# A change to a kernel

A Trainium2 kernel in raw Bass for eight cores. Each change is traced through the code before it is run; then its result is given, and at the end why.

## The inputs

The reference program's inputs, by name, type and shape, before any split over the cores:

~~~text
L0_attn_hidden_states: float32 [2, 1024, 256]
L0_attn_Wq: float32 [256, 256]
L0_attn_Wk: float32 [256, 64]
L0_attn_Wv: float32 [256, 64]
L0_attn_Wo: float32 [256, 256]
L0_ffn_w1: float32 [704, 256]
L0_ffn_w2: float32 [704, 256]
L0_ffn_w3: float32 [256, 704]
L1_attn_wq: float32 [2048, 256]
L1_attn_wk: float32 [512, 256]
L1_attn_wv: float32 [512, 256]
L1_attn_wo: float32 [256, 2048]
L1_ffn_w1: float32 [1024, 256]
L1_ffn_b1: float32 [1024]
L1_ffn_w2: float32 [256, 1024]
L1_ffn_b2: float32 [256]
~~~

## The kernel

This version passes the check below. Parts that the changes do not touch are left out, as marked.

~~~python
from contextlib import ExitStack
import numpy as np
import concourse.bass as bass
from concourse import mybir
F32 = mybir.dt.float32
F16 = mybir.dt.float16
U32 = mybir.dt.uint32
ALU = mybir.AluOpType
ACT = mybir.ActivationFunctionType
AX = mybir.AxisListType
CORES = 8
P = 128
B, S, DM = 2, 1024, 256
# ... lines 14 to 16 left out
SO = WIN + OWN
# ... lines 18 to 21 left out
NOWN = OWN // P
GROUPS = ((0, WIN + P), (WIN + P, SO))
# ... lines 24 to 27 left out
KC = DM // P
# ... lines 29 to 36 left out
MT = [(g, j, i) for g in range(NG) for j in range(KV0) for i in range(GQC[g] // P)]
# ... lines 38 to 40 left out
QTILES = -(-SO // P)
# ... lines 42 to 44 left out
NF0 = len(FC0)
# ... lines 46 to 48 left out
NQB = P // QB
# ... lines 50 to 52 left out
NU = NOWN * GP1
NR = KV1 * D1
F1 = 1024
NF1 = F1 // P
NPAIR = NF1 // 2
U_PIECES = 8
# ... lines 59 to 61 left out
def build(nc, x_in, cos0, sin0, cos1, sin1, ident, pick, mask, wqkv0, wo0, w1, w2, w3,
          wq1, wk1, wv1, wo1, f1w1, f1b1, f1w2, f1b2, out):
    ctx = ExitStack()
    with ctx:
        def sb(name, shape, dt=F32):
            return ctx.enter_context(nc.sbuf_tensor(name, shape, dt))
        def sem(name):
            return ctx.enter_context(nc.semaphore(name))
        psum = ctx.enter_context(nc.psum_tensor("psum", [P, 8, BANK], F32))
        def bank(i):
            return psum[:, i, :]
        def bank16(i):
            return psum[:, i, :].bitcast(F16)
        def shared(name, words):
            area = sb(name, [P, words])
            def part():
# ... lines 78 to 85 left out
            return part
        id32 = sb("id32", [P, P])
# ... lines 88 to 95 left out
        wo0_s = sb("wo0_s", [P, KV0, DM])
# ... lines 97 to 99 left out
        wo1_s = sb("wo1_s", [P, H1 * D1 // P, DM])
        t1 = sb("t1", [P, KC, F0], F16)
        t2 = sb("t2", [P, KC, F0], F16)
        t3 = sb("t3", [P, NF0, DM], F16)
        u1 = sb("u1", [P, KC, F1], F16)
        u2 = sb("u2", [P, NF1, DM], F16)
        b1c = sb("b1c", [P, NF1])
        b2r = sb("b2r", [P, DM])
# ... lines 108 to 112 left out
        x = sb("x", [P, NT, DM])
        xn = sb("xn", [P, NT, DM])
# ... lines 115 to 121 left out
        xhi = sb("xhi", [P, KC, SO], F16)
        xlo = sb("xlo", [P, KC, SO], F16)
        KT1 = sb("KT1", [P, GP1, SO])
        area0 = shared("area0", 3 * NK * DM)
        cut = area0()
        xk = cut(NK * DM).rearrange("p (t d) -> p t d", t=NK)
        xkn = cut(NK * DM).rearrange("p (t d) -> p t d", t=NK)
# ... lines 129 to 162 left out
        hid1 = cut(NPAIR * 2 * P).rearrange("p (r f n) -> p r f n", r=NPAIR, f=2)
# ... lines 164 to 168 left out
        area2 = shared("area2", 2 * KC * F0 + NF0 * DM + 2 * KC * F1)
# ... lines 170 to 172 left out
        raw3 = cut(NF0 * DM)
        raw4 = cut(KC * F1)
        raw5 = cut(NF1 * DM)
# ... lines 176 to 189 left out
        wo1_loaded = sem("wo1_loaded")
# ... lines 191 to 209 left out
        xn_ready = sem("xn_ready")
        xn_moved = sem("xn_moved")
        xT_ready = sem("xT_ready")
        qkv_ready = sem("qkv_ready")
        v0_out = sem("v0_out")
        rope_mul = sem("rope_mul")
        rope_done = sem("rope_done")
        hi_done = sem("hi_done")
        lo_done = sem("lo_done")
        qa_ready = sem("qa_ready")
        qb_ready = sem("qb_ready")
        kT_ready = sem("kT_ready")
        qa_moved = sem("qa_moved")
        qb_moved = sem("qb_moved")
        kT_moved = sem("kT_moved")
        half_ready = sem("half_ready")
        half_done = sem("half_done")
        comb_done = sem("comb_done")
        max_ready = sem("max_ready")
        max_done = sem("max_done")
        mrow_ready = sem("mrow_ready")
        mrow_moved = sem("mrow_moved")
        st_ready = sem("st_ready")
        exp_done = sem("exp_done")
        pv_done = sem("pv_done")
        osum_done = sem("osum_done")
        den_ready = sem("den_ready")
        orec_done = sem("orec_done")
        o_done = sem("o_done")
        wo_ready = sem("wo_ready")
        xa_res = sem("xa_res")
        hi2_done = sem("hi2_done")
        lo2_done = sem("lo2_done")
        up_ready = sem("up_ready")
        gate_done = sem("gate_done")
        hid_done = sem("hid_done")
        hhi_done = sem("hhi_done")
# ... lines 247 to 252 stand in the diff
        xh_done = sem("xh_done")
        xo_moved = sem("xo_moved")
        pj_ready = sem("pj_ready")
        pj_read = sem("pj_read")
        pj_rot = sem("pj_rot")
        tr_ready = sem("tr_ready")
        tr_moved = sem("tr_moved")
        vp_ready = sem("vp_ready")
        vp_moved = sem("vp_moved")
        vb_placed = [sem(f"vb_placed{i}") for i in range(NT)]
        sc_ready = sem("sc_ready")
        sT_done = sem("sT_done")
        mx_done = sem("mx_done")
        mb_done = sem("mb_done")
        sub_done = sem("sub_done")
        ex_done = sem("ex_done")
        sm_done = sem("sm_done")
        sb_done = sem("sb_done")
        rc_done = sem("rc_done")
        nrm_done = sem("nrm_done")
        pT_done = sem("pT_done")
        pv1_ready = sem("pv1_ready")
        pv1_moved = sem("pv1_moved")
        op_done = sem("op_done")
        xc_res = sem("xc_res")
        block = ctx.enter_context(nc.Block())
        dve, act, pe, pool = nc.vector, nc.scalar, nc.tensor, nc.gpsimd
        MM = pe.matmul
        LN_ORDER = [(0, t) for t in range(NK)] + [(1, 0), (1, 2), (2, 0), (2, 2), (1, 1), (2, 1), (3, 0), (3, 1)]
        def ln_index(use, t):
            return LN_ORDER.index((use, t))
        def ln_stats(e, use, t):
            i = ln_index(use, t)
            rows = P if use == 0 else ROWS[t]
# ... lines 287 to 290 left out
        def ln_pow(e, use, t, n=1):
            i = ln_index(use, t)
# ... lines 293 to 295 left out
            pool.tensor_scalar(r, mv[0:rows, i:i + n, 1], EPS, None, ALU.add).then_inc(eps_added, n)
            e.wait_ge(eps_added, i + n)
            pool.tensor_tensor(r, r, mhalf[0:rows, 0:n], ALU.pow).then_inc(rstd_ready, n)
        def ln_norm(e, use, t):
            i = ln_index(use, t)
            rows = P if use == 0 else ROWS[t]
            e.wait_ge(rstd_ready, i + 1)
            if use >= 2:
                e.wait_ge(xn_moved, ln_index(use - 1, t) + 1)
            src, dst = (xk[:, t, :], xkn[:, t, :]) if use == 0 else (x[0:rows, t, :], xn[0:rows, t, :])
            dve.tensor_scalar(dst, src, mv[0:rows, i, 0:1], rstd[0:rows, i:i + 1], ALU.subtract, ALU.mult).then_inc(xn_ready, 1)
        def ln_turn(e, use, t, dst):
            rows = P if use == 0 else ROWS[t]
            src = xkn[:, t, :] if use == 0 else xn[0:rows, t, :]
            e.wait_ge(xn_ready, ln_index(use, t) + 1)
            for k in range(KC):
                last = pe.transpose(dst[:, k, :], src[:, k * P:(k + 1) * P], id32[0:rows, 0:rows])
# ... lines 313 to 337 left out
        nth = [[s[0] for s in slots[:n + 1]].count(kind) for n, (kind, _, _) in enumerate(slots)]
# ... lines 339 to 346 left out
        def query_pieces(u):
            for g, (a, b) in enumerate(GROUPS):
# ... lines 349 to 351 left out
        def exp_count(step, part=0):
            return 2 * step + part if step < SB else 2 * SB + step - SB
        def score_bank(step, part=0):
            return 4 + (2 * step + part) % 3 if step < SB else 5 + (step - SB) % 2
        def group_size(step):
            a, b = GROUPS[GJ[step // NK][0]]
            return b - a
        WO_BANK = {0: 2, 2: 3, 1: 4}
        TURN_BANK = (3, 5)
        UP_BANKS = ((4, 2), (6, 7))
        DOWN_BANK = {0: 3, 2: 4, 1: 7}
        def up_index(layer, g, f):
            return NF0 * g + f if layer == 0 else 2 * NF0 + NF1 * g + f
        def columns(layer, g):
            return GROUPS[g] if layer == 0 else (COL0[g], COL0[g] + P)
        def split_high(e, layer, g):
            a, b = columns(layer, g)
            src = bank(TURN_BANK[g] if layer == 0 else 2)[:, 0:KC * (b - a)].rearrange("p (k s) -> p k s", k=KC)
            e.wait_ge(xn_moved, ln_index(1, GTILES[g][-1]) + 1 if layer == 0 else ln_index(3, g) + 1)
            act.copy(xhi[:, :, a:b], src).then_inc(hi2_done, 1)
        def split_low(e, layer, g):
            a, b = columns(layer, g)
            src = bank(TURN_BANK[g] if layer == 0 else 2)[:, 0:KC * (b - a)].rearrange("p (k s) -> p k s", k=KC)
            e.wait_ge(hi2_done, 2 * layer + g + 1)
            dve.tensor_tensor(xlo[:, :, a:b], src, xhi[:, :, a:b], ALU.subtract).then_inc(lo2_done, 1)
        def split_hidden(e, g, f):
            engine = pool if g == 0 else dve
            a, b = GROUPS[g]
            n, size = up_index(0, g, f), FC0[f]
            h = hid[0:size, n % NFR, 0:b - a]
            e.wait_ge(hid_done, n + 1)
            engine.tensor_copy(hhi[0:size, f, a:b], h).then_inc(hhi_done, 1)
            e.wait_ge(hhi_done, n + 1)
            engine.tensor_tensor(hlo[0:size, f, a:b], h, hhi[0:size, f, a:b], ALU.subtract).then_inc(hlo_done, 1)
        def split_pair(e, t, q):
            a, b = columns(1, t)
            n = up_index(1, t, 2 * q)
            two = slice(2 * q, 2 * q + 2)
            e.wait_ge(gate_done, n + 2)
            dve.tensor_copy(hhi[:, two, a:b], hid1[:, q, :, :]).then_inc(hhi_done, 2)
# ... lines 392 to 398 stand in the diff
            return bank(PAIR_BANKS[q])[:, 0:2 * P].rearrange("p (f s) -> p f s", f=2)
        def minus_max(e, engine, u):
            e.wait_ge(mb_done, u + 1)
            if u >= 2:
                e.wait_ge(pT_done, u - 1)
            engine.tensor_tensor(sE[:, u % 2, :].rearrange("p (m c) -> p m c", c=QB),
                                 sT[:, u % 2, :].rearrange("p (m c) -> p m c", c=QB),
                                 mboth[:, u % 2, :].unsqueeze(2).to_broadcast([P, NM, QB]), ALU.subtract).then_inc(sub_done, 1)
        def normalise(e, engine, u):
            e.wait_ge(rc_done, u + 1)
            v = sE[:, u % 2, :].rearrange("p (m c) -> p m c", c=QB)
            engine.tensor_tensor(v, v, sboth[:, u % 2, :].unsqueeze(2).to_broadcast([P, NM, QB]), ALU.mult).then_inc(nrm_done, 1)
        V_ORDER = (0, 2, 1)
        VP = tuple((q, part, ev) for q in range(NQB) for part in range(2) for ev in range(2))
        def value_moves(i):
            t = V_ORDER[i]
            first = NQB * t if t < NOWN else -1
            return [(q, part, ev, first + q + part) for q, part, ev in VP
                    if q < ROWS[t] // QB and 0 <= first + q + part < NOWN * NQB]
        V_MOVES = [16 * len(value_moves(i)) for i in range(NT)]
        RAW_W = [wk1_s[:]] + [wq1_s[:, :, g * NR:(g + 1) * NR] for g in range(GP1)]
        RAW_W.insert(2, wv1_s[:])
        V_PIECE = 2
        def weight_piece(u):
            g = None if u is None else u % GP1
            return 0 if g is None else (1 if g == 0 else g + 2)
        def weight_halves(n):
            if n == 0:
                return halves0[:, :, 0, :], halves0[:, :, 1, :]
            both = RAW_W[n - 1].bitcast(F16)
            return both[:, :, 0:NR], both[:, :, NR:2 * NR]
        def weight_high(e, n):
            if n == 0:
                e.wait_ge(l1_loaded, 16 * 6)
# ... lines 433 to 440 left out
        def _(e):
# ... lines 442 to 450 left out
            loads(rawt_loaded,
                  (raw1.rearrange("p (k f) -> p k f", k=KC), w1.rearrange("(k p) f -> p k f", p=P)),
                  (raw2.rearrange("p (k f) -> p k f", k=KC), w2.rearrange("(k p) f -> p k f", p=P)),
                  (raw3.rearrange("p (k f) -> p k f", f=DM)[:, 0:5, :], w3[0:640, :].rearrange("(k p) f -> p k f", p=P)),
                  (raw3[0:64, 5 * DM:], w3[640:704, :]))
            loads(rawu_loaded,
                  (raw4.rearrange("p (k f) -> p k f", k=KC), f1w1.rearrange("(k p) f -> p k f", p=P)),
                  (raw5.rearrange("p (k f) -> p k f", f=DM), f1w2.rearrange("(k p) f -> p k f", p=P)))
# ... lines 459 to 471 left out
            loads(wo1_loaded,
                  (wo1_s[:], wo1.rearrange("(k p) f -> p k f", p=P)),
                  (b1c[:], f1b1),
                  (b2r[:], f1b2.rearrange("(a n) -> a n", a=1).to_broadcast([P, DM])))
            for i in range(NT):
# ... lines 477 to 479 left out
                for q, part, ev, b in value_moves(i):
                    quad = QB * (2 * part + ev)
# ... lines 482 to 488 left out
        def _(e):
# ... lines 490 to 492 left out
            def half(m, second, b):
                MM(bank(b), queries(m), KT[:, MT[m][1], second * BANK:(second + 1) * BANK], start=True, stop=True).then_inc(half_ready, 1)
            e.wait_ge(warm_zeroed, 1)
            def keep_warm(n, b):
                for _ in range(n):
                    MM(bank(b), warm[:, 0:P], warm[:], start=True, stop=True)
# ... lines 499 to 504 left out
            def qkv0(u):
# ... lines 506 to 511 left out
                first = 0 if u < QTILES else H0 * D0
                for k in range(KC):
                    last = MM(bank(2 + u % 2)[:, first:QKV0], xkT[:, k, u * P:(u + 1) * P], wqkv0_s[:, k, first:],
# ... lines 515 to 539 left out
            def slot(n):
# ... lines 541 to 555 left out
                elif kind == "max":
                    kv = MT[which][1]
                    for part in range(2):
                        last = MM(bank(b + part), queries(which), KT[:, kv, part * BANK:(part + 1) * BANK], start=True, stop=True)
                    last.then_inc(max_ready, 1)
                elif kind == "row":
# ... lines 562 to 566 left out
                    for i, m in enumerate(max_tiles(which)):
                        last = MM(dst[:, i * P:(i + 1) * P], mneg[:, m:m + 1], id16[:],
                                  start=True, stop=True, is_transpose=True, tile_position=(0, TW))
                    last.then_inc(mrow_ready, 1)
                else:
# ... lines 572 to 575 left out
                    MM(bank(b)[:, 0:n], pick_s[:], osum[:, 0:n], start=True, stop=True).then_inc(den_ready, 1)
            def weight_totals():
# ... lines 578 to 580 left out
                MM(bank(SUM_BANK)[:, 0:6], ones[:], wabs[:, 0:6], start=True, stop=False, skip_group_check=True)
                MM(bank(SUM_BANK)[:, 2:3], ones[:], wabs[:, 3:4], start=False, stop=True, skip_group_check=True).then_inc(sum_ready, 1)
            def scores0(step, part):
                r, kt = divmod(step, NK)
                g, j = GJ[r]
                if kt == 0 and part == 0:
                    e.wait_ge(mrow_moved, r + 1)
                used = [exp_count(n, i) for n in range(max(0, step - 2), step) for i in range(2 if n < SB else 1)
                        if score_bank(n, i) == score_bank(step, part)]
                if used:
                    e.wait_ge(exp_done, used[-1] + 1)
                first, heads = (G0 * j + 2 * part, 2) if g == 0 else (G0 * j, G0)
                q = QT[g][:, first:first + heads, :].rearrange("p h s -> p (h s)")
                MM(bank(score_bank(step, part))[:, 0:heads * group_size(step)], KT[:, j, kt * P:(kt + 1) * P], q,
                   start=True, stop=True).then_inc(st_ready, 1)
            def products(step):
# ... lines 597 to 604 left out
                for h in range(G0):
                    last = MM(psum[QD * h:QD * h + QD, 7, 0:n], V0[:, kt, GJ[r][1], :], prob0[:, step % PR, h * n:(h + 1) * n],
                              start=(kt == 0), stop=(kt == NK - 1), tile_position=(0, QD * h))
                last.then_inc(pv_done, 1)
            def out0(t, j):
                last = MM(bank(WO_BANK[t])[0:ROWS[t], 0:DM], on[:, j, COL0[t]:COL0[t] + ROWS[t]], wo0_s[:, j, :],
# ... lines 611 to 618 left out
            def up0(g, f):
                a, b = GROUPS[g]
                n, size = up_index(0, g, f), FC0[f]
# ... lines 622 to 629 left out
                for i, w in enumerate((t1, t2)):
                    for k in range(KC):
                        for part, xs in enumerate((xhi, xlo)):
                            last = MM(o[:, i, 0:b - a], w[:, k, f * P:f * P + size], xs[:, k, a:b],
                                      start=(k == 0 and part == 0), stop=(k == KC - 1 and part == 1))
                last.then_inc(up_ready, 1)
            def down0(t):
# ... lines 637 to 639 left out
                else:
                    e.wait_ge(hid_done, NF0 * (g + 1))
                for f, size in enumerate(FC0):
                    e.wait_ge(hlo_done, up_index(0, g, f) + 1)
                    for part, hs in enumerate((hhi, hlo)):
                        last = MM(bank(DOWN_BANK[t])[0:ROWS[t], 0:DM], hs[0:size, f, COL0[t]:COL0[t] + ROWS[t]], t3[0:size, f, :],
                                  start=(f == 0 and part == 0), stop=(f == NF0 - 1 and part == 1))
                last.then_inc(down_ready, 1)
# ... lines 648 to 653 left out
            def halves_product(o, t, piece):
# ... lines 655 to 657 left out
                terms = [(xs, k, w) for k in range(KC) for xs, w in ((xqhi, high), (xqhi, low), (xqlo, high))]
                for i, (xs, k, w) in enumerate(terms):
                    last = MM(o[0:rows, :], xs[:, k, cols], w[:, k, :], start=(i == 0), stop=(i == len(terms) - 1))
# ... lines 661 to 698 left out
            def turn_heads(n):
# ... lines 700 to 703 left out
                for c in range(4):
                    last = pe.transpose(bank(3)[:, c * P:c * P + rows], rot[0:rows, n % 2, c * P:(c + 1) * P], id32[0:rows, 0:rows])
# ... lines 706 to 715 left out
            def scores(u):
# ... lines 717 to 719 left out
                if u >= 2:
                    e.wait_ge(sT_done, u - 1)
# ... lines 722 to 726 left out
                MM(bank(o)[:, 0:LQ], id16[:], mask16[:, 1 if s == 0 else 0, :], start=True, stop=False, skip_group_check=True)
                for q in range(NQB):
                    for part in range(2):
                        k0 = (NQB * s + q + 1 - part) * QB
                        for ev in range(2):
                            quad = 32 * (2 * part + ev)
                            rows = slice(ev * D1, (ev + 1) * D1)
                            last = MM(psum[quad:quad + 32, o, q * P:(q + 1) * P], KT1[rows, gp, k0:k0 + QB],
                                      QT1[rows, u % 2, :, q * QB:(q + 1) * QB],
                                      start=False, stop=True, tile_position=(ev * D1, quad), skip_group_check=True)
                last.then_inc(sc_ready, 1)
            def outputs(u):
# ... lines 739 to 741 left out
                if u == 0:
                    for i in range(2):
                        e.wait_ge(vb_placed[i], V_MOVES[i])
                    e.wait_ge(hid_done, 2 * NF0)
                if u == GP1:
                    e.wait_ge(vb_placed[2], V_MOVES[2])
                e.wait_ge(pT_done, u + 1)
                for q in range(NQB):
                    o = bank(6).rearrange("p (h s) -> p h s", h=G1)[:, :, q * QB:(q + 1) * QB]
                    last = MM(o, Vb[:, NQB * s + q, gp, :],
                              PT[:, u % 2, q * P:(q + 1) * P].rearrange("p (h s) -> p h s", h=G1), start=True, stop=True)
                last.then_inc(pv1_ready, 1)
            def out1(u):
                s, gp = u // GP1, u % GP1
                e.wait_ge(pv1_moved, u + 1)
                if u == 0:
                    e.wait_ge(wo1_loaded, 16 * 3)
                    e.wait_ge(xb_res, NT)
                if u == GP1:
                    e.wait_ge(xc_res, 1)
                for h in range(G1):
                    last = MM(bank(7)[:, s * DM:(s + 1) * DM], OT1[:, u % 2, h, :], wo1_s[:, G1 * gp + h, :],
                              start=(gp == 0 and h == 0), stop=(gp == GP1 - 1 and h == G1 - 1))
                last.then_inc(op_done, 1)
            def turn1(t):
                if t:
                    e.wait_ge(lo2_done, 2 + t)
                ln_turn(e, 3, t, bank(2)[:, 0:KC * P].rearrange("p (k s) -> p k s", k=KC))
            def up1(f):
                a, b = columns(1, 0)
                if f == 0:
                    e.wait_ge(lo2_done, 3)
                    e.wait_ge(u_done, U_PIECES // 2)
                    e.wait_ge(pj_read, NPJ)
                    e.wait_ge(tr_moved, NPJ)
                if f >= len(UP1_BANKS):
                    e.wait_ge(gate_done, 2 * NF0 + f - len(UP1_BANKS) + 1)
                for k in range(KC):
                    for part, xs in enumerate((xhi, xlo)):
# ... lines 781 to 819 stand in the diff
            qkv0(1)
            turn_keys(3)
            turn_keys(4)
            qkv0(2)
            qkv0(3)
            turn_keys(5)
            for n in range(2):
                turn_qk(n)
                qkv0(n + 4)
            turn_keys(6)
            turn_keys(7)
            for n in range(2, 4):
                turn_qk(n)
                qkv0(n + 4)
            for n in range(2):
                turn_qk(n + 4)
                first_half(n)
            for n in range(2, 4):
                first_half(n)
                turn_qk(n + 4)
            first_half(4)
            keep_warm(2, 4)
            slot(0)
            slot(1)
            keep_warm(2, 4)
            for n in range(2, 8):
                slot(n)
            keep_warm(2, 4)
            weight_totals()
            for n in range(-1, 1):
                attend(n)
                slot(n + 9)
            attend(1)
            for n in range(2, 4):
                attend(n)
# ... lines 855 to 960 left out
            scores(2)
            turn_heads(5)
            project(6)
            project(7)
            scores(3)
            values(2)
            project(8)
            outputs(0)
            for n in range(6, 8):
                turn_heads(n)
                project(n + 3)
            scores(4)
            outputs(1)
            for n in range(2):
                turn_heads(n + 8)
                out1(n)
            scores(5)
            outputs(2)
            scores(6)
            turn_heads(10)
            for n in range(2, 4):
                outputs(n + 1)
                out1(n)
            scores(7)
            outputs(5)
            out1(4)
            turn1(0)
            outputs(6)
            out1(5)
            out1(6)
            up1(0)
            outputs(7)
            up1(1)
            up1(2)
# ... lines 995 to 1010 stand in the diff
            for dst, src in ((wqkv0_s[:], wqkv0.rearrange("(k p) f -> p k f", p=P)),
                             (c0[:].rearrange("p t c -> p (t c)"), cos0), (s0[:].rearrange("p t c -> p (t c)"), sin0)):
                e.dma_start(dst, src).then_inc(loaded, 16)
            sums = ((P, raw1), (P, raw2), (P, raw3[:, 0:5 * DM]), (64, raw3[0:64, 5 * DM:]), (P, raw4), (P, raw5))
            def weight_sum(n):
                rows, raw = sums[n]
                e.wait_ge(rawt_loaded if n < 4 else rawu_loaded, 64 if n < 4 else 32)
                if n == 0:
                    e.wait_ge(wzero, 1)
                else:
                    e.wait_ge(absdone, n)
                sizes = work16[0:rows, 0:raw.shape[1]] if n < 4 else (u1, u2)[n - 4][:].rearrange("p k f -> p (k f)")
                act.activation(sizes, raw, ACT.Abs, accum_out=wabs[0:rows, n:n + 1]).then_inc(absdone, 1)
            def move_keys(t):
                e.wait_ge(xn_moved, t + 1)
                act.copy(xkT[:, :, t * P:(t + 1) * P],
                         bank(t % 2)[:, 0:KC * P].rearrange("p (k s) -> p k s", k=KC)).then_inc(xT_ready, 1)
            def move_qkv(u):
                e.wait_ge(qkv_ready, u + 1)
                if u >= QR:
                    e.wait_ge(lo_done, u - QR + 1)
                ps = bank(2 + u % 2)
                h0 = 0 if u < QTILES else H0
                act.copy(qk32[:, u % QR, h0:, 8:16],
                         ps[:, h0 * D0:HD0 * D0].rearrange("p (h d) -> p h d", d=D0)[:, :, 8:16])
                act.copy(V0[:, u, :, 0:D0],
                         ps[:, HD0 * D0:QKV0].rearrange("p (h d) -> p h d", d=D0)).then_inc(v0_out, 1)
            def qk_high(u):
                e.wait_ge(rope_done, u + 1)
                e.wait_ge(v0_out, u + 1)
                if u >= QR:
                    if u - QR < QTILES:
                        e.wait_ge(qb_ready, u - QR + 1)
                    e.wait_ge(kT_ready, u - QR + 1)
# ... lines 1045 to 1068 left out
            def exps0(step):
                g = GJ[step // NK][0]
                n = (2 if g == 0 else G0) * group_size(step)
                for part in range(2 - g):
                    e.wait_ge(st_ready, exp_count(step, part) + 1)
                    if step >= PR:
                        e.wait_ge(pv_done, step - PR + 1)
                    act.activation(prob0[:, step % PR, part * n:(part + 1) * n], bank(score_bank(step, part))[:, 0:n], ACT.Exp,
                                   scale=float(D0) ** -0.5).then_inc(exp_done, 1)
            def gates(g, f):
                n, size = up_index(0, g, f), FC0[f]
                a, b = GROUPS[g]
                e.wait_ge(up_ready, n + 1)
                if n >= NFR:
                    e.wait_ge(hid_done, n - NFR + 1)
                act.activation(gate[0:size, n % NFR, 0:b - a], bank(UP_BANKS[g][f % 2])[0:size, 0:b - a], ACT.Tanh, scale=0.5
                               ).then_inc(gate_done, 1)
            def move_x(t):
                e.wait_ge(xn_moved, ln_index(2, t) + 1)
                act.copy(xqhi[:, :, COL0[t]:COL0[t] + ROWS[t]],
                         bank(2)[:, 0:KC * ROWS[t]].rearrange("p (k s) -> p k s", k=KC)).then_inc(xh_done, 1)
            def move_heads(n):
                t, u = PROJ[n]
                rows = ROWS[t]
                e.wait_ge(tr_ready, n + 1)
                src = bank(3).rearrange("p (c s) -> p c s", c=4)[:, :, 0:rows]
                if u is None:
                    act.copy(KT1[:, :, COL0[t]:COL0[t] + rows], src).then_inc(tr_moved, 1)
                else:
                    if u >= 2:
                        e.wait_ge(sc_ready, u - 1)
                    act.copy(QT1[:, u % 2, :, :], src).then_inc(tr_moved, 1)
            def move_values(i):
                rows = ROWS[V_ORDER[i]]
                e.wait_ge(vp_ready, i + 1)
                act.copy(vals[0:rows, i, :], bank(2)[0:rows, :]).then_inc(vp_moved, 1)
            def exps(u):
                e.wait_ge(sub_done, u + 1)
                act.activation(sE[:, u % 2, :], sE[:, u % 2, :], ACT.Exp, scale=float(D1) ** -0.5).then_inc(ex_done, 1)
            def move_outputs(u):
                e.wait_ge(pv1_ready, u + 1)
                if u >= 2:
                    e.wait_ge(op_done, u - 1)
                act.copy(OT1[:, u % 2, :, :], bank(6).rearrange("p (h s) -> p h s", h=G1)).then_inc(pv1_moved, 1)
            def gelus(f):
                e.wait_ge(up_ready, up_index(1, 0, f) + 1)
# ... lines 1115 to 1122 stand in the diff
            move_qkv(0)
            move_qkv(1)
            move_keys(3)
            qk_high(0)
            move_keys(4)
            for n in range(1, 3):
                move_qkv(n + 1)
                qk_high(n)
            move_qb(0)
            move_qkv(4)
            qk_high(3)
            move_keys(5)
            move_qb(1)
            move_keys(6)
            move_keys(7)
            move_qb(2)
            move_qkv(5)
            qk_high(4)
            move_qkv(6)
            weight_sum(0)
            qk_high(5)
            qk_high(6)
            move_qkv(7)
            weight_sum(1)
            qk_high(7)
            for n in range(2, 6):
                weight_sum(n)
            row(0)
            for n in range(7):
                exps0(n)
            row(1)
            exps0(7)
            exps0(8)
            weight_high(e, 0)
# ... lines 1157 to 1259 left out
        def _(e):
# ... lines 1261 to 1268 left out
            def thresholds():
                e.wait_ge(sum_ready, 1)
                for row, sign in enumerate((1.0, -1.0)):
                    dve.tensor_scalar(thr[:, row, 0:3], bank(SUM_BANK)[:, 0:3], sign * 0.5 / (DM * F0), sign * 0.5e-8, ALU.mult, ALU.add
                                      ).then_inc(thr_done, 1)
                    dve.tensor_scalar(thr[:, row, 3:5], bank(SUM_BANK)[:, 4:6], sign / (DM * F1), 0.7, ALU.mult, ALU.mult
# ... lines 1275 to 1278 left out
            def rope0(u):
# ... lines 1280 to 1299 left out
                dve.tensor_tensor(qk32[:, u % QR, h0:, 0:8], ropeA[:, h0:, :], ropeB[:, h0:, :], ALU.add).then_inc(rope_done, 1)
# ... lines 1301 to 1312 left out
            def empty(n):
                kind, which, b = slots[n]
                if kind == "half":
                    half_max(which, 1, b)
                    if which == NH - 1:
                        e.wait_ge(half_done, 2 * NH)
                        first = len(MT)
                        dve.tensor_tensor(mneg[:, 0:NH], mneg[:, first:first + NH], mneg[:, first + NH:first + 2 * NH],
# ... lines 1321 to 1326 left out
                elif kind == "out":
                    g, j = GJ[which]
                    first, end = GROUPS[g]
# ... lines 1330 to 1332 left out
                    inverse = bank(b)[:, 0:end - first]
                    dve.reciprocal(inverse, inverse).then_inc(orec_done, 1)
                    e.wait_ge(orec_done, which + 1)
                    dve.tensor_tensor(on[:, j, first:end], osum[:, 0:end - first], inverse, ALU.mult).then_inc(o_done, 1)
            def residual(use, t, src, done):
                dve.tensor_tensor(x[0:ROWS[t], t, :], src, x[0:ROWS[t], t, :], ALU.add).then_inc(done, 1)
            def hidden(g, f):
                n, size = up_index(0, g, f), FC0[f]
                a, b = GROUPS[g]
                e.wait_ge(gate_done, n + 1)
                if n >= NFR:
                    e.wait_ge(hlo_done, n - NFR + 1)
                dve.scalar_tensor_tensor(hid[0:size, n % NFR, 0:b - a], gate[0:size, n % NFR, 0:b - a], 1.0,
                                         bank(UP_BANKS[g][f % 2])[0:size, GN:GN + b - a], ALU.add, ALU.mult).then_inc(hid_done, 1)
            def after_down0(i):
                t = ORDER[i]
                e.wait_ge(down_ready, i + 1)
                rows = x[0:ROWS[t], t, :]
                dve.scalar_tensor_tensor(rows, bank(DOWN_BANK[t])[0:ROWS[t], 0:DM], 0.5, rows, ALU.mult, ALU.add).then_inc(xb_res, 1)
                e.wait_ge(xb_res, i + 1)
                ln_stats(e, 2, t)
            def after_out0(t):
# ... lines 1355 to 1357 left out
                residual(1, t, bank(WO_BANK[t])[0:ROWS[t], 0:DM], xa_res)
# ... lines 1359 to 1386 left out
            def turn_max(u):
# ... lines 1388 to 1390 left out
                dve.transpose(sT[:, u % 2, :], bank(4 + u % 2)[:, 0:LQ]).then_inc(sT_done, 1)
                e.wait_ge(sT_done, u + 1)
                dve.tensor_reduce(smax[:, u % 2, :], sT[:, u % 2, :].rearrange("p (m c) -> p m c", c=QB), AX.X, ALU.max
                                  ).then_inc(mx_done, 1)
                e.wait_ge(mx_done, u + 1)
                both_parts(mboth, smax, u, ALU.max, mb_done)
            def denominators(u):
                e.wait_ge(ex_done, u + 1)
                if u >= 2:
                    e.wait_ge(nrm_done, u - 1)
                dve.tensor_reduce(ssum[:, u % 2, :], sE[:, u % 2, :].rearrange("p (m c) -> p m c", c=QB), AX.X, ALU.add
                                  ).then_inc(sm_done, 1)
                e.wait_ge(sm_done, u + 1)
                both_parts(sboth, ssum, u, ALU.add, sb_done)
                e.wait_ge(sb_done, u + 1)
                dve.reciprocal(sboth[:, u % 2, :], sboth[:, u % 2, :]).then_inc(rc_done, 1)
            def turn_back(u):
                e.wait_ge(nrm_done, u + 1)
                if u >= 2:
                    e.wait_ge(pv1_ready, u - 1)
                dve.transpose(PT[:, u % 2, :], sE[:, u % 2, :]).then_inc(pT_done, 1)
            def after_out1(t):
                e.wait_ge(op_done, GP1 * (t + 1))
                residual(3, t, bank(7)[:, t * DM:(t + 1) * DM], xc_res)
                e.wait_ge(xc_res, t + 1)
                ln_stats(e, 3, t)
            def ternary(n):
                w, part = divmod(n, U_PIECES // 2)
                cols = slice(part * 2 * KC * F1 // U_PIECES, (part + 1) * 2 * KC * F1 // U_PIECES)
                raw = (raw4, raw5)[w][:, cols]
                if n == 0:
                    e.wait_ge(thr_done, THR_OPS)
                else:
                    e.wait_ge(u_done, n)
                dve.tensor_scalar(less16[:], raw, thr[:, 1, 3 + w:4 + w], None, ALU.is_le).then_inc(less_done, 1)
                e.wait_ge(less_done, n + 1)
                dve.scalar_tensor_tensor((u1, u2)[w][:].rearrange("p k f -> p (k f)")[:, cols], raw, thr[:, 0, 3 + w:4 + w],
# ... lines 1428 to 1433 stand in the diff
            for n in range(3):
                ln_norm(e, 0, n)
            for n in range(4, 8):
                key_stats(n)
            ln_norm(e, 0, 3)
            ln_norm(e, 0, 4)
            rope0(0)
            rope0(1)
            ln_norm(e, 0, 5)
            for n in range(2, 4):
                ln_norm(e, 0, n + 4)
                rope0(n)
            move_qa(0)
            move_k(0)
            rope0(4)
            for n in range(1, 3):
                move_qa(n)
                move_k(n)
            for n in range(3, 5):
                rope0(n + 2)
                move_k(n)
            first_half_max(0)
            rope0(7)
            for n in range(1, 3):
                move_k(n + 4)
                first_half_max(n)
            first_half_max(3)
            move_k(7)
            first_half_max(4)
            for n in range(7):
                empty(n)
            empty(8)
            thresholds()
            for n in range(9, 12):
# ... lines 1468 to 1578 left out
        def _(e):
# ... lines 1580 to 1588 left out
            ln_pow(e, 0, 2, 2)
            ln_pow(e, 0, 4, 2)
            e.wait_ge(ident_loaded, 16)
            pool.tensor_copy(id16[:], id32[:]).then_inc(id16_done, 1)
            ln_pow(e, 0, 6, 2)
            def qk_low(u):
                e.wait_ge(hi_done, u + 1)
                if u < QTILES:
                    q16 = T16[:, u % QR, 0:H0, :].rearrange("p h (r d) -> p h r d", r=4)
                    pool.tensor_tensor(q16[:, :, 1:4:2, :], qk32[:, u % QR, 0:H0, :].unsqueeze(2).to_broadcast([P, H0, 2, D0]),
                                       q16[:, :, 0:4:2, :], ALU.subtract)
                k16 = T16[:, u % QR, H0:HD0, :].rearrange("p h (r d) -> p h r d", r=4)
                pool.tensor_tensor(k16[:, :, 2:4, :], qk32[:, u % QR, H0:HD0, :].unsqueeze(2).to_broadcast([P, KV0, 2, D0]),
                                   k16[:, :, 0:2, :], ALU.subtract).then_inc(lo_done, 1)
            flat = "p k f -> p (k f)"
            pieces = ((0, P, raw1, t1[:].rearrange(flat)), (1, P, raw2, t2[:].rearrange(flat)),
                      (2, P, raw3[:, 0:5 * DM], t3[:, 0:5, :].rearrange(flat)), (2, 64, raw3[0:64, 5 * DM:], t3[0:64, 5, :]))
            def ternary(n):
                i, rows, raw, q = pieces[n]
                less = work16[0:rows, 0:raw.shape[1]]
                if n:
                    e.wait_ge(qstep, 3 * n)
                else:
                    e.wait_ge(thr_done, THR_OPS)
                pool.tensor_scalar(q, raw, thr[0:rows, 0, i:i + 1], None, ALU.is_gt).then_inc(qstep, 1)
                e.wait_ge(qstep, 3 * n + 1)
                pool.tensor_scalar(less, raw, thr[0:rows, 1, i:i + 1], None, ALU.is_lt).then_inc(qstep, 1)
                e.wait_ge(qstep, 3 * n + 2)
                pool.tensor_tensor(q, q, less, ALU.subtract).then_inc(qstep, 1)
            def zero_values():
                e.wait_ge(qkv_ready, NK)
                pool.memset(Vb, 0.0).then_inc(vb_zeroed, 1)
            def rotate(n):
                rows = ROWS[PROJ[n][0]]
                e.wait_ge(pj_read, n + 1)
# ... lines 1624 to 1629 stand in the diff
            weight_low(e, 0)
            zero_values()
            ternary(1)
            weight_low(e, 1)
            ternary(2)
            ternary(3)
            weight_low(e, 2)
            ln_pow(e, 1, 0)
            ln_pow(e, 1, 2)
            for n in range(6):
                split_hidden(e, 0, n)
            weight_low(e, 3)
            ln_pow(e, 2, 0)
            ln_pow(e, 2, 2)
            rotate(0)
            weight_low(e, 4)
            rotate(1)
            ln_pow(e, 1, 1)
            rotate(2)
            weight_low(e, 5)
            rotate(3)
            rotate(4)
            ln_pow(e, 2, 1)
            minus_max(e, pool, 0)
            rotate(5)
            minus_max(e, pool, 1)
            normalise(e, pool, 0)
            rotate(6)
            normalise(e, pool, 1)
            minus_max(e, pool, 2)
            rotate(7)
            normalise(e, pool, 2)
            for n in range(3, 5):
                rotate(n + 5)
                minus_max(e, pool, n)
            normalise(e, pool, 3)
            rotate(10)
            normalise(e, pool, 4)
            minus_max(e, pool, 5)
            minus_max(e, pool, 6)
            normalise(e, pool, 5)
# ... lines 1671 to 1676 stand in the diff
    inv0 = (1.0 / 10000.0 ** (np.arange(0, D0 // 2, 2, dtype=np.float32) / np.float32(D0 // 2))).astype(np.float32)
    a0 = pos[:, None] * inv0[None, :]
    cos0 = np.repeat(np.cos(a0), 2, axis=1).astype(np.float32)
    sin0 = np.stack([-np.sin(a0), np.sin(a0)], axis=-1).reshape(S, 8).astype(np.float32)
    inv1 = (1.0 / 10000.0 ** (np.arange(0, D1, 2, dtype=np.float32) / np.float32(D1))).astype(np.float32)
    a1 = pos[:SO, None] * inv1[None, :]
    cos1 = np.cos(a1).astype(np.float32)
    sin1 = np.concatenate([-np.sin(a1), np.sin(a1)], axis=1).astype(np.float32)
    def tiles(table):
        t = np.zeros((P, NT, table.shape[1]), np.float32)
        for i in range(NT):
            t[0:ROWS[i], i] = table[COL0[i]:COL0[i] + ROWS[i]]
        return t.reshape(P, -1)
    def packed(table):
        return np.ascontiguousarray(table.reshape(NK, P, -1).transpose(1, 0, 2).reshape(P, -1))
    key, query = np.arange(QB)[:, None], np.arange(QB)[None, :]
    own = np.where(key <= query, 0.0, MASKED)
    before = np.where(key >= query, 0.0, MASKED)
    mask = np.zeros((2, 2, QB, 2, NQB, G1, QB), np.float16)
    for part, block in enumerate((own, before)):
        mask[part] = block[None, :, None, None, None, :]
    if chunk == 0:
        mask[1, :, :, 1, 0] = MASKED
    pick = np.zeros((P, P), np.float32)
    for h in range(G0):
        pick[QD * h + D0, QD * h:QD * (h + 1)] = 1.0
    return {"cos0": packed(cos0), "sin0": packed(sin0), "cos1": tiles(cos1), "sin1": tiles(sin1),
            "ident": np.eye(P, dtype=np.float32), "pick": pick, "mask": mask.reshape(P, 2 * LQ)}
def kernel(**inputs):
    import concourse.bacc as bacc
    from concourse.bass_utils import run_bass_kernel_spmd
    a = {k: np.ascontiguousarray(v) for k, v in inputs.items()}
    wq1 = a["L1_attn_wq"].T.reshape(DM, GP1, 2, G1, D1).transpose(0, 1, 3, 2, 4).reshape(DM, H1 * D1)
    wo1 = a["L1_attn_wo"].T.reshape(GP1, 2, G1, D1, DM).transpose(0, 2, 1, 3, 4).reshape(H1 * D1, DM)
    weights = {
# ... lines 1712 to 1715 left out
        "f1w1": a["L1_ffn_w1"].T, "f1b1": a["L1_ffn_b1"].reshape(NF1, P).T, "f1w2": a["L1_ffn_w2"].T, "f1b2": a["L1_ffn_b2"],
# ... lines 1717 to 1725 left out
    out = nc.dram_tensor("out_0", (OWN, DM), F32, kind="ExternalOutput").ap()
    build(nc, *args, out)
    r = run_bass_kernel_spmd(nc, cores, core_ids=list(range(CORES)))
    return np.concatenate([r.results[c]["out_0"] for c in range(CORES)], axis=0).reshape(B, S, DM)
~~~

## The check

Each version is built for the chip and then run in the instruction-level simulator with its race detector on. The run must end, and the outputs must be finite and agree with the reference within bounds. A version can fail by a data race, a semaphore race, a deadlock, NaN or inf, wrong values, a read of memory that it has not written, or a refusal by the build. The simulator fills memory that was never written with NaN and refuses most reads of bytes that still belong to an earlier tile.

## Change 1, to the kernel above

~~~diff
--- before.py
+++ after.py
@@ -247,6 +247,7 @@
         hlo_done = sem("hlo_done")
         down_ready = sem("down_ready")
         xb_res = sem("xb_res")
+        b2_done = sem("b2_done")
         xd_res = sem("xd_res")
         wh_done = sem("wh_done")
         wl_done = sem("wl_done")
@@ -392,7 +393,8 @@
             e.wait_ge(hhi_done, n + 2)
             dve.tensor_tensor(hlo[:, two, a:b], hid1[:, q, :, :], hhi[:, two, a:b], ALU.subtract).then_inc(hlo_done, 2)
         UP1_BANKS = (0, 1, 3)
-        PAIR_BANKS = (6, 3, 0, 1)
+        PAIR_BANKS = {2: 6, 3: 3}
+        SINGLE_BANKS = (0, 1, 2, 7)
         def up1_bank(f):
             return UP1_BANKS[f % len(UP1_BANKS)]
         def pair_area(q):
@@ -781,39 +783,44 @@
                         last = MM(bank(up1_bank(f))[:, 0:P], u1[:, k, f * P:(f + 1) * P], xs[:, k, a:b],
                                   start=(k == 0 and part == 0), stop=(k == KC - 1 and part == 1))
                 last.then_inc(up_ready, 1)
+            def gelu_of(b):
+                e.wait_ge(gate_done, 2 * NF0 + max(f for f in range(NF1) if up1_bank(f) == b) + 1)
             def pair_bias(q):
-                if q == 0:
+                if PAIR_BANKS[q] == 6:
                     e.wait_ge(pv1_moved, NU)
                 else:
-                    held = max(f for f in range(NF1) if up1_bank(f) == PAIR_BANKS[q])
-                    e.wait_ge(gate_done, 2 * NF0 + held + 1)
+                    gelu_of(PAIR_BANKS[q])
                 MM(pair_area(q), id32[:], b1c[:, 2 * q:2 * q + 2].unsqueeze(2).to_broadcast([P, 2, P]),
                    start=True, stop=False, skip_group_check=True)
-            def up1_pair(q):
+            def up1_last(f):
                 a, b = columns(1, 1)
-                if q == 0:
+                biased = f >= len(SINGLE_BANKS)
+                if f == 0:
                     e.wait_ge(lo2_done, 4)
-                for i in range(2):
-                    f = 2 * q + i
-                    for k in range(KC):
-                        for part, xs in enumerate((xhi, xlo)):
-                            last = MM(pair_area(q)[:, i, :], u1[:, k, f * P:(f + 1) * P], xs[:, k, a:b],
-                                      start=False, stop=(k == KC - 1 and part == 1), skip_group_check=True)
-                last.then_inc(up_ready, 2)
+                    e.wait_ge(xc_res, 2)
+                if f < 2:
+                    gelu_of(SINGLE_BANKS[f])
+                o = pair_area(f // 2)[:, f % 2, :] if biased else bank(SINGLE_BANKS[f])[:, 0:P]
+                for k in range(KC):
+                    for part, xs in enumerate((xhi, xlo)):
+                        last = MM(o, u1[:, k, f * P:(f + 1) * P], xs[:, k, a:b],
+                                  start=(not biased and k == 0 and part == 0), stop=(k == KC - 1 and part == 1),
+                                  skip_group_check=biased)
+                last.then_inc(up_ready, 1)
             def down_bias(t):
-                if t == 0:
+                MM(bank(4 + t)[:, 0:DM], id32[:], b2r[:], start=True, stop=False)
+            def down1(t, first, end):
+                a, b = columns(1, t)
+                if t == 0 and first == 0:
                     e.wait_ge(sT_done, NU)
-                MM(bank(4 + t)[:, 0:DM], id32[:], b2r[:], start=True, stop=False)
-            def down1(t):
-                a, b = columns(1, t)
-                if t == 0:
                     e.wait_ge(u_done, U_PIECES)
-                for f in range(NF1):
+                for f in range(first, end):
                     e.wait_ge(hlo_done, up_index(1, t, f) + 1)
                     for part, hs in enumerate((hhi, hlo)):
                         last = MM(bank(4 + t)[:, 0:DM], hs[:, f, a:b], u2[:, f, :],
-                                  start=False, stop=(f == NF1 - 1 and part == 1))
-                last.then_inc(down_ready, 1)
+                                  start=(t == 0 and f == 0 and part == 0), stop=(f == NF1 - 1 and part == 1))
+                if end == NF1:
+                    last.then_inc(down_ready, 1)
             for n in range(3):
                 turn_keys(n)
             qkv0(0)
@@ -995,16 +1002,21 @@
             out1(7)
             for n in range(3, 8):
                 up1(n)
-            for n in range(3):
+            for n in PAIR_BANKS:
                 pair_bias(n)
+            e.wait_ge(sT_done, NU)
+            down_bias(1)
             turn1(1)
-            pair_bias(3)
-            down_bias(0)
-            down_bias(1)
+            down1(0, 0, 2)
+            down1(0, 2, 4)
+            for n in range(4):
+                up1_last(n)
+            down1(0, 4, 6)
+            for n in range(4, 8):
+                up1_last(n)
+            down1(0, 6, 8)
             for n in range(NPAIR):
-                up1_pair(n)
-            down1(0)
-            down1(1)
+                down1(1, 2 * n, 2 * n + 2)
         @block.scalar
         def _(e):
             e.dma_start(id32[:], ident).then_inc(ident_loaded, 16)
@@ -1115,8 +1127,14 @@
                 act.activation(hid1[:, f // 2, f % 2, :], bank(up1_bank(f))[:, 0:P], ACT.Gelu, bias=b1c[:, f:f + 1]).then_inc(gate_done, 1)
             def gelu_pair(q):
                 n = up_index(1, 1, 2 * q)
+                e.wait_ge(hlo_done, up_index(1, 0, 2 * q) + 2)
+                if q not in PAIR_BANKS:
+                    for i in range(2):
+                        f = 2 * q + i
+                        e.wait_ge(up_ready, n + i + 1)
+                        act.activation(hid1[:, q, i, :], bank(SINGLE_BANKS[f])[:, 0:P], ACT.Gelu, bias=b1c[:, f:f + 1]).then_inc(gate_done, 1)
+                    return
                 e.wait_ge(up_ready, n + 2)
-                e.wait_ge(hlo_done, up_index(1, 0, 2 * q) + 2)
                 act.activation(hid1[:, q, :, :], pair_area(q), ACT.Gelu).then_inc(gate_done, 2)
             for n in range(3):
                 move_keys(n)
@@ -1428,6 +1446,8 @@
                                          less16[:], ALU.is_ge, ALU.subtract).then_inc(u_done, 1)
             def after_down1(t):
                 e.wait_ge(down_ready, NT + t + 1)
+                if t == 0:
+                    e.wait_ge(b2_done, 1)
                 residual(4, t, bank(4 + t)[:, 0:DM], xd_res)
             for n in range(4):
                 key_stats(n)
@@ -1624,6 +1644,10 @@
                 if n >= 2:
                     e.wait_ge(tr_ready, n - 1)
                 pool.tensor_tensor(rot[0:rows, n % 2, :], rA[0:rows, n % 2, :], rB[0:rows, n % 2, :], ALU.add).then_inc(pj_rot, 1)
+            def add_bias(t):
+                e.wait_ge(wo1_loaded, 16 * 3)
+                e.wait_ge(xn_ready, ln_index(3, t) + 1)
+                pool.tensor_tensor(x[:, t, :], x[:, t, :], b2r[:], ALU.add).then_inc(b2_done, 1)
             for n in range(8):
                 qk_low(n)
             ternary(0)
@@ -1671,6 +1695,7 @@
             normalise(e, pool, 6)
             ln_pow(e, 3, 0)
             normalise(e, pool, 7)
+            add_bias(0)
             ln_pow(e, 3, 1)
 def tables(chunk):
     pos = np.roll(np.arange(S, dtype=np.float32), WIN - OWN * chunk)
~~~

### Trace

1. Hunks, in order.
- New semaphore `b2_done`.
- `PAIR_BANKS` becomes `{2: 6, 3: 3}`; `SINGLE_BANKS = (0, 1, 2, 7)` is new.
- PE functions: `gelu_of`; `pair_bias` by bank; `up1_last(f)` in place of `up1_pair(q)`, with `up_ready` +1 per f; `down_bias` without its wait; `down1(t, first, end)`.
- PE order: biases for pairs 2 and 3, `down_bias(1)`, `turn1(1)`, then `down1(0, ...)` woven through `up1_last`.
- ACT: `gelu_pair` takes its `hlo_done` wait first and, for pairs 0 and 1, reads single banks with a bias operand.
- DVE: `after_down1(0)` waits `b2_done`.
- Pool: `add_bias(0)` adds `b2r` into `x[:, 0, :]`, between `normalise(7)` and `ln_pow(e, 3, 1)`.

2. Bank 0 and 1 reuse. Does `up1_last(0)` overwrite what a Gelu still reads? `up1_bank` gives bank 0 to f = 0, 3, 6, bank 1 to 1, 4, 7 and bank 3 to 2, 5. `gelu_of(0)` waits `gate_done` 2·NF0+7 and `gelu_of(1)` waits 2·NF0+8. Those are the Gelus of f = 6 and f = 7, the last readers. Earlier projection users are behind `e.wait_ge(pj_read, NPJ)` in `up1(0)`. Banks 0 and 1 are free when written.

3. Bank 2, f = 2. `turn1(1)` transposes into it; ACT's `split_high` and DVE's `split_low` read it. `up1_last(0)` waits `lo2_done` 4, and `split_low` for g = 1 itself waits `hi2_done` 4, so both reads are over. The same wait covers the `xhi` and `xlo` columns that the matmul streams.

4. Bank 7, f = 3. `out1` leaves both tiles' projections there, and `residual(3, t, bank(7)...)` reads them with `xc_res` +1 each. `up1_last(0)` has `e.wait_ge(xc_res, 2)`, and PE issues f = 3 afterwards. The second residual, which reads columns DM to 2·DM of the same bank, has therefore ended. No collision.

5. Banks 6 and 3, biased pairs. `pair_bias(2)` takes the bank 6 branch and waits `pv1_moved` NU, after the last `move_outputs`. `pair_bias(3)` waits `gate_done` 2·NF0+6, the Gelu of f = 5, bank 3's last reader; `tr_moved` NPJ was met at `up1(0)`. The start=True bias matmul covers 2·P = 256 columns; f = 4, 5 and f = 6, 7 then accumulate with start=False. By the Trainium skill's PSUM page, first_mm clears bits over the output's bank only and a write sets those columns' bits, so the later matmuls add onto the bias. No other first_mm touches banks 6 or 3 after that.

6. Counts. `up_index(1, 1, f)` is 2·NF0+8+f. `up1` gives eight increments and `up1_last` eight more, in f order. `gelu_pair(0)`: f = 0 waits 2·NF0+9, f = 1 waits +10. `gelu_pair(1)`: n = 2·NF0+10, waits +11 and +12. `gelu_pair(3)` waits +16, so ACT reads bank 3 only once f = 7 is finished. `gate_done` rises by 1+1 or by 2 per pair, hence `split_pair`'s n + 2 still means both halves. The early `return` skips only the paired activation and its `up_ready` wait.

7. `hid1` reuse: the `hlo_done` wait for tile 0's pair precedes both single activations, so DVE has finished reading `hid1[:, q]`. Closed.

8. Down projection. Does bank 4 start properly without its bias? `start=(t == 0 and f == 0 and part == 0)` makes the first matmul of tile 0 a first_mm. The later calls (2,4), (4,6), (6,8) pass start=False on bank 4, and the work between them goes to other banks. Tile 1 has start=False everywhere over `down_bias(1)` in bank 5. Both banks' score reads are covered: an explicit `e.wait_ge(sT_done, NU)` stands before `down_bias(1)`. `b2r` is loaded, since `out1(0)` waited `wo1_loaded` 48. `down_ready` rises once per tile, at end == 8, in tile order. Bank 4 is read by DVE only after that.

9. Could the woven order hang? `down1(0, 0, 2)` stands before `up1_last` and waits `u_done` 8 and `hlo_done` 2·NF0+1 and +2. The latter need tile 0's Gelus, all from `up1` issued earlier. On DVE, `split_pair(1, q)` waits cumulative `hhi_done`, which includes all tile 0 pairs, so it cannot precede them. After `turn1(1)`, ACT's `split_high` and DVE's `split_low` can go on without `up1_last`. Before `turn1(1)` PE now needs gate 2·NF0+6, where the old `pair_bias(2)` needed +7, so that part is looser. An exception is `u_done` 8: the old order asked for it after `up1_pair`. If a `ternary` call stood behind `split_pair(1, 0)` on DVE there would be a cycle; the DVE call list is left out, so nothing printed shows one.

10. `add_bias(0)`: who else touches `x` tile 0? It is written by `residual(3, 0)`, read by `ln_stats` and by `ln_norm(3, 0)`. `LN_ORDER` puts (3, 0) at index 14, so Pool waits `xn_ready` 15; DVE increments in order and the norm is the last reader. The norm itself needs `rstd_ready` through the stats, so the earlier accesses are ordered too. The next access, `residual(4, 0)`, has `b2_done` 1 before it. The shape is 128 rows: `value_moves` treats t < NOWN as full tiles and t = 2 as the short one, so `x[:, 0, :]` matches `ROWS[0]`. All operands are SBUF fp32, which Pool may use. `b2r` is behind `wo1_loaded` 48, all three DMAs at 16 each.

11. Could Pool block there? `xn_ready` 15 needs `ln_pow(e, 3, 0)`, issued earlier on Pool. `normalise(7)` is also earlier. The following `ln_pow(e, 3, 1)` is needed only by `ln_norm(3, 1)`, index 15, after index 14. DVE thus reaches `ln_norm(3, 0)` without it. No cycle.

12. Values. Tile 0 obtains x + b2 + down, tile 1 x + (b2 + down). Pairs 0 and 1 get b1 as an activation bias `b1c[:, f:f + 1]`; pairs 2 and 3 get it in PSUM. Each bias appears exactly once. hhi and hlo columns differ between tiles, so an early `down1(0)` does not meet writes for tile 1.

13. Weighing: every new bank reuse has a closing wait and all counts agree. The riskiest new access is Pool's in-place write of `x[:, 0, :]`, closed by `e.wait_ge(xn_ready, ln_index(3, t) + 1)` and `e.wait_ge(b2_done, 1)`. What remains is the unseen place of the last `ternary` calls against the earlier `u_done` wait. The forecast is that the version passes.

Verdict before the run: it passes the check (chance of passing: 84 in 100).

### Result

The version passed the check. It also gave the right result on a Trainium2 chip.

## Why change 1 passed

A near version failed with a data race:

~~~text
PsumBankConflict: PSUM bank conflict (core 0): Activation READ(psum) and the earlier PE WRITE(psum) both use PSUM bank 0, partitions 0-31, and nothing orders them: the earlier instruction is PE instruction #1141 and engine Activation is only synchronized with PE instructions through #1137.
Prior Instruction I-1759 :  PE Matmult out=[dt.float32@psum_set+128:[[4096, 128], [1, 128]]] in=[dt.float16@xlo_set+448:[[576, 128], [1, 128]], dt.float16@u1_set+1152:[[2048, 128], [1, 128]]] start_tensor_calc=False stop_tensor_calc=True tile_size=(128, 128) tile_position=(0, 0)  update:S[up_ready]++1
[cut]
~~~

From that version to this one (the hunks that bear on the fault; 2 others are left out):

~~~diff
--- before.py
+++ after.py
@@ -394,6 +394,6 @@
             dve.tensor_tensor(hlo[:, two, a:b], hid1[:, q, :, :], hhi[:, two, a:b], ALU.subtract).then_inc(hlo_done, 2)
         UP1_BANKS = (0, 1, 3)
-        PAIR_BANKS = (0, 1, 6, 3)
-        BIASED_PAIRS = (2, 3)
+        PAIR_BANKS = {2: 6, 3: 3}
+        SINGLE_BANKS = (0, 1, 2, 7)
         def up1_bank(f):
             return UP1_BANKS[f % len(UP1_BANKS)]
@@ -784,29 +784,28 @@
                                   start=(k == 0 and part == 0), stop=(k == KC - 1 and part == 1))
                 last.then_inc(up_ready, 1)
-            def pair_free(q):
+            def gelu_of(b):
+                e.wait_ge(gate_done, 2 * NF0 + max(f for f in range(NF1) if up1_bank(f) == b) + 1)
+            def pair_bias(q):
                 if PAIR_BANKS[q] == 6:
                     e.wait_ge(pv1_moved, NU)
                 else:
-                    held = max(f for f in range(NF1) if up1_bank(f) == PAIR_BANKS[q])
-                    e.wait_ge(gate_done, 2 * NF0 + held + 1)
-            def pair_bias(q):
-                pair_free(q)
+                    gelu_of(PAIR_BANKS[q])
                 MM(pair_area(q), id32[:], b1c[:, 2 * q:2 * q + 2].unsqueeze(2).to_broadcast([P, 2, P]),
                    start=True, stop=False, skip_group_check=True)
-            def up1_pair(q):
+            def up1_last(f):
                 a, b = columns(1, 1)
-                biased = q in BIASED_PAIRS
-                if q == 0:
+                biased = f >= len(SINGLE_BANKS)
+                if f == 0:
                     e.wait_ge(lo2_done, 4)
-                if not biased:
-                    pair_free(q)
-                for i in range(2):
-                    f = 2 * q + i
-                    for k in range(KC):
-                        for part, xs in enumerate((xhi, xlo)):
-                            last = MM(pair_area(q)[:, i, :], u1[:, k, f * P:(f + 1) * P], xs[:, k, a:b],
-                                      start=(not biased and k == 0 and part == 0), stop=(k == KC - 1 and part == 1),
-                                      skip_group_check=biased)
-                    last.then_inc(up_ready, 1)
+                    e.wait_ge(xc_res, 2)
+                if f < 2:
+                    gelu_of(SINGLE_BANKS[f])
+                o = pair_area(f // 2)[:, f % 2, :] if biased else bank(SINGLE_BANKS[f])[:, 0:P]
+                for k in range(KC):
+                    for part, xs in enumerate((xhi, xlo)):
+                        last = MM(o, u1[:, k, f * P:(f + 1) * P], xs[:, k, a:b],
+                                  start=(not biased and k == 0 and part == 0), stop=(k == KC - 1 and part == 1),
+                                  skip_group_check=biased)
+                last.then_inc(up_ready, 1)
             def down_bias(t):
                 MM(bank(4 + t)[:, 0:DM], id32[:], b2r[:], start=True, stop=False)
@@ -1130,9 +1129,9 @@
                 n = up_index(1, 1, 2 * q)
                 e.wait_ge(hlo_done, up_index(1, 0, 2 * q) + 2)
-                if q not in BIASED_PAIRS:
+                if q not in PAIR_BANKS:
                     for i in range(2):
                         f = 2 * q + i
                         e.wait_ge(up_ready, n + i + 1)
-                        act.activation(hid1[:, q, i, :], pair_area(q)[:, i, :], ACT.Gelu, bias=b1c[:, f:f + 1]).then_inc(gate_done, 1)
+                        act.activation(hid1[:, q, i, :], bank(SINGLE_BANKS[f])[:, 0:P], ACT.Gelu, bias=b1c[:, f:f + 1]).then_inc(gate_done, 1)
                     return
                 e.wait_ge(up_ready, n + 2)
~~~

The easiest place to break was the new per-f release. `up1_last` raises `up_ready` once per f, and `gelu_pair` for pairs 0 and 1 waits only `n + i + 1`, so ACT may read f = 0 while PE writes f = 1. `SINGLE_BANKS = (0, 1, 2, 7)` keeps this right: f = 0 to 3 each have a bank of their own. Pairs 2 and 3 still share a bank between two halves, but there one activation waits `n + 2`, after both.

The near version also raised `up_ready` per f and read each half at `n + i + 1`, but from `pair_area(q)[:, i, :]`, with pair 0 wholly in bank 0. Its message shows this: the PE write goes to `psum_set+128`, the second half of the pair area in bank 0, with `u1_set+1152` = 1024 + 128, so k = 1, f = 1. ACT was synchronised only through #1137. Each f takes four matmuls, so #1137 ends f = 0 and #1141 ends f = 1. The ACT instruction is cut from the message; it is likely the Gelu of f = 0.

The deciding rule is in the message and on the PSUM skill page: two engines collide on bank and quadrant, even at disjoint columns.

The trace in hindsight. Step 6 came nearest to the deciding point: it recounted the waits `+9` to `+12` for the singles and +16 for pair 3. Yet for f = 0 to 3 the trace never set the Gelu of f beside PE's write of f + 1, and step 13 named Pool's write of `x[:, 0, :]` as the riskiest access instead. Steps 2 to 4 cover older readers of banks 0, 1, 2 and 7, not that overlap. Step 9 rested on the left-out DVE call list; the completed run settles its doubt about the `ternary` calls and `u_done`.

To carry over. When a release is split from once per PSUM bank to once per half, check that the consumer of the first half does not read a bank the matmuls are still writing; disjoint columns do not separate two engines.
